# A change to a kernel

A Trainium2 kernel in raw Bass. Each change is traced through the code before it is run; then its result is given, and at the end why.

## The inputs

From the reference program:

~~~python
kernel_name = 'mk_flamingo_gated_d1_seqx_r4_7cdfb2'
~~~

The reference program's inputs, by name, type and shape:

~~~text
x: float32 [8, 512, 256]
ctx_512: float32 [8, 512, 128]
g_xattn: float32 [1]
g_ffn: float32 [1]
L0_xattn_Wq: float32 [256, 1024]
L0_xattn_Wk: float32 [128, 1024]
L0_xattn_Wv: float32 [128, 1024]
L0_xattn_Wo: float32 [1024, 256]
L0_xattn_bo: float32 [256]
L0_ffn_gate_w: float32 [8, 256]
L0_ffn_expert_w: float32 [8, 256, 256]
L0_ffn_expert_b: float32 [8, 256]
~~~

## The kernel

This version passes the check below. Parts that the changes do not touch are left out, as marked.

~~~python
import math
from contextlib import ExitStack
import concourse.bass as bass
from concourse import mybir
F32 = mybir.dt.float32
F32R = mybir.dt.float32r
F16 = mybir.dt.float16
ALU = mybir.AluOpType
ACT = mybir.ActivationFunctionType
AX = mybir.AxisListType
P = 128
BATCHES, TOKENS, DIM = 8, 512, 256
CTX, HEADS, HEAD = 128, 16, 64
INNER = HEADS * HEAD
EXPERTS = 8
TT = TOKENS // P
LC = DIM // P
PAIRS = HEADS // 2
HALVES = INNER // 512
EC = EXPERTS * DIM // 512
GROUP = 2
EPS = 1e-5
SCALE = HEAD ** -0.5
P_SHIFT = 7 * math.log(2.0)
V_RANGE = 30000.0
ROUNDS = PAIRS // GROUP
MT = TT // 2
HH = HEADS // HALVES
PRO, FIRST, LOOP, LAST, EPI = "pro", "first", "loop", "last", "epi"
def jobs_of(kind, h, t):
    jobs = []
    if h % 2 == 0 and t == 0:
        jobs.append(("k", (h + 2) // 2 % PAIRS))
    if h % 2 and t == TT - 1:
        jobs.append(("q", (h + 3) // 2 % PAIRS))
    if h % 2 and t == 2:
        jobs.append(("ot", (h - 3) // 2 % PAIRS))
    if h % 4 == 2 and t in (1, 3):
        jobs.append(("wo", (h - 6) // 4 % ROUNDS, t // 2))
    jobs += PLACED.get((h, t), [])
    absent = {FIRST: [("ot", PAIRS - 1)] + [("wo", ROUNDS - 1, j) for j in range(MT)] + EXPERT_JOBS,
              LOOP: [], LAST: NEXT_JOBS}[kind]
    return [name for name in jobs if name not in absent]
NEXT_JOBS = [("xt", 0), ("xt", 1), ("bound",), ("q", 0), ("k", 0)] + [("v", t, 0) for t in range(TT)] + [("q", 1)]
PLACED = {
    (0, 2): [("v", 0, 1)], (2, 2): [("v", 1, 1)], (4, 2): [("v", 2, 1)], (6, 2): [("v", 3, 1)],
    (4, 1): [("x2t", 0)], (4, 3): [("x2t", 1)], (5, 1): [("router",)], (6, 0): [("logits",)],
    (8, 1): [("gates",), ("expert", 0, 0)], (8, 2): [("expert", 0, 1)], (8, 3): [("bias", 0), ("bias", 1)],
    (9, 2): [("bound",)], (12, 1): [("xt", 0)], (12, 2): [("xt", 1)],
    (14, 2): [("v", 0, 0)], (15, 0): [("v", 1, 0)], (15, 1): [("v", 2, 0)], (15, 2): [("v", 3, 0)],
}
for _n in range(2, TT * EC):
    _h = 8 + _n // 2
    PLACED.setdefault((_h, (_n % 2) if _h % 2 else 3 * (_n % 2)), []).append(("expert", _n // EC, _n % EC))
SUMMED = [name for _at in sorted(PLACED) for name in PLACED[_at] if name[0] in ("bias", "expert")]
EXPERT_JOBS = [name for _at in sorted(PLACED) for name in PLACED[_at]
               if name[0] in ("x2t", "router", "logits", "gates", "bias", "expert")]
JOBS = {PRO: NEXT_JOBS, EPI: [("ot", PAIRS - 1)] + [("wo", ROUNDS - 1, j) for j in range(MT)] + EXPERT_JOBS}
for _kind in (FIRST, LOOP, LAST):
    JOBS[_kind] = [name for _h in range(HEADS) for _t in range(TT) for name in jobs_of(_kind, _h, _t)]
SPLIT = ("q", "k", "v", "xt", "ot", "x2t")
HI = {kind: [n for n in names if n[0] in SPLIT] for kind, names in JOBS.items()}
BANKS = 3
assert len(JOBS[LOOP]) % BANKS == 0
VALUES_SLOT = 2
ROW_UNIT = 3
LOGITS_AT = (6, 2)
ROUTE_SLOTS = [(6, 3), (7, 0), (7, 1), (7, 2), (7, 3), (8, 0)]
def maximum_at(kind, h, t):
    g, u = (h + 1, t + TT // 2) if t < TT // 2 else (h + 2, t - TT // 2)
    return (g, u) if g < HEADS or kind != LAST else None
def taken_in(kind, h, t):
    names = jobs_of(kind, *((h, t - 1) if t else (h - 1, TT - 1))) if (h, t) != (0, 0) else []
    return names + (jobs_of(kind, h, t) if (h, t) == (HEADS - 1, TT - 1) else [])
class Iteration:
    def __init__(self, kind, b):
        self.kind, self.b = kind, b
    def start(self, lists):
        n = {kind: len(names) for kind, names in lists.items()}
        return {PRO: 0, FIRST: n[PRO], LOOP: (self.b - 1) * n[LOOP] + (n[PRO] + n[FIRST]),
                LAST: n[PRO] + n[FIRST] + (BATCHES - 2) * n[LOOP],
                EPI: n[PRO] + n[FIRST] + (BATCHES - 2) * n[LOOP] + n[LAST]}[self.kind]
    def done(self, lists, name):
        return self.start(lists) + (lists[self.kind].index(name) + 1)
    def done_before(self, lists, name):
        before = {FIRST: PRO, LOOP: LOOP, LAST: LOOP, EPI: LAST}[self.kind]
        return self.start(lists) - (len(lists[before]) - lists[before].index(name) - 1)
    def bank(self, name):
        start = len(JOBS[PRO]) + len(JOBS[FIRST]) if self.kind == LOOP else self.start(JOBS)
        return (start + JOBS[self.kind].index(name)) % BANKS
def build(nc, x, kv_t, g_xattn, g_ffn, wq, wk, wv, wo, bo, gate_t, expert_t, expert_b, out):
# ... lines 92 to 95 left out
    with ctx:
        def sb(name, shape, dt=F32):
            return ctx.enter_context(nc.sbuf_tensor(name, shape, dt))
        def bank(name):
            return ctx.enter_context(nc.psum_tensor(name, [P, 512], F32))
        def sem(name):
            return ctx.enter_context(nc.semaphore(name))
# ... lines 103 to 126 left out
        QA = sb("QA", [P, 4, TOKENS], F32R)
        QB = sb("QB", [P, 4, TOKENS], F32R)
        KA = sb("KA", [P, 4, TOKENS], F32R)
        KB = sb("KB", [P, 4, TOKENS], F32R)
        pf = sb("pf", [P, TT, TOKENS])
        p_s = sb("p_s", [P, 2, 2, TT, TOKENS], F16)
# ... lines 133 to 140 left out
        v_div = sb("v_div", [P, 1])
        v_mul = sb("v_mul", [P, 1])
        o_mul = sb("o_mul", [P, 1])
        rden = sb("rden", [P, TT])
# ... lines 145 to 156 left out
        MX = [bank("MX0"), bank("MX1")]
        ST = [bank("ST0"), bank("ST1")]
        MB = [bank(f"MB{n}") for n in range(BANKS)]
        PV = bank("PV")
        flat = p_s[:, :, :, :, :].rearrange("p a b c d -> p (a b c d)").bitcast(F32)
        stage_q = pf[:, :, :].rearrange("p a b -> p (a b)")
        stage_k, stage_v = flat[:, 0:INNER], flat[:, INNER:2 * INNER]
        late_stage = acc[:, :, :].rearrange("p t d -> p (t d)")
        wq_in, wk_in, wv_in, small_in = sem("wq_in"), sem("wk_in"), sem("wv_in"), sem("small_in")
        late_in = sem("late_in")
        w_hi, w_lo = sem("w_hi"), sem("w_lo")
        late_hi, late_lo = sem("late_hi"), sem("late_lo")
        const_pool, const_dve = sem("const_pool"), sem("const_dve")
        tanh_done = sem("tanh_done")
        x_in, kv_in = sem("x_in"), sem("kv_in")
        x_bias = sem("x_bias")
        ln1_step, ln1_var, ln1_rstd, ln1_done = sem("ln1_step"), sem("ln1_var"), sem("ln1_rstd"), sem("ln1_done")
        ln2_step, ln2_var, ln2_rstd, ln2_done = sem("ln2_step"), sem("ln2_var"), sem("ln2_rstd"), sem("ln2_done")
        kv_hi, kv_lo = sem("kv_hi"), sem("kv_lo")
        kmax_step, kmax_done = sem("kmax_step"), sem("kmax_done")
        scale_step, scale_done, o_mul_done = sem("scale_step"), sem("scale_done"), sem("o_mul_done")
        job_ready, job_hi, job_free = sem("job_ready"), sem("job_hi"), sem("job_free")
        q_dup = [sem("q_dup0"), sem("q_dup1")]
        k_dup = [sem("k_dup0"), sem("k_dup1")]
        max_ready, max_free = sem("max_ready"), sem("max_free")
        st_ready, st_free = sem("st_ready"), sem("st_free")
        p_hi, p_lo = sem("p_hi"), sem("p_lo")
        pv_ready, den_ready, o_ready = sem("pv_ready"), sem("den_ready"), sem("o_ready")
        lg_shift, lg_exp, comb_ready = sem("lg_shift"), sem("lg_exp"), sem("comb_ready")
        gate_step, sum_step = sem("gate_step"), sem("sum_step")
        y_out = sem("y_out")
        block = ctx.enter_context(nc.Block())
        def max_count(b, h, t):
            return b * (HEADS * TT) + (h * TT + t + 1)
        def st_unit(b, h, t):
            last = isinstance(b, int) and (b, h) == (BATCHES - 1, HEADS - 1)
            return h * (TT + 1) + (t if t < ROW_UNIT or last else t + 1)
        def st_count(b, h, t):
            return b * (HEADS * (TT + 1)) + (st_unit(b, h, t) + 2)
        def st_bank(b, h, t):
            return ST[(st_unit(b, h, t) + 1) % 2]
        def row_unit(h):
            return (h - 1) * (TT + 1) + ROW_UNIT
        def row_count(b, h):
            if h == 0 and isinstance(b, int) and b == 0:
                return 1
            return b * (HEADS * (TT + 1)) + (row_unit(h) + 2)
        def row_bank(h):
            return ST[(row_unit(h) + 1) % 2]
        def half_count(b, h, j):
            return b * (HEADS * 2) + (h * 2 + j + 1)
        def head_count(b, h):
            return b * HEADS + (h + 1)
        def dup_count(b, p):
            return 16 * (b * (PAIRS // 2) + (p // 2 + 1))
# ... lines 212 to 216 left out
        def late_raw(n):
            return late_stage.rearrange("p (c n) -> p c n", c=4) if n < 2 else late_stage
        CONST_POOL = EXPERTS + 5
        CONST_DVE = 4
        def run(engine, step=None, slot=None, before=None, after=None):
            def turn(it):
                if before:
                    before(it)
                for h in range(HEADS):
                    if step:
                        step(it, h)
                    for t in range(TT if slot else 0):
                        slot(it, h, t)
                if after:
                    after(it)
            turn(Iteration(FIRST, 0))
            with engine.Fori(1, BATCHES - 1) as b:
                turn(Iteration(LOOP, b))
            turn(Iteration(LAST, BATCHES - 1))
        @block.sync
        def _(sp):
# ... lines 238 to 248 left out
            def copy(it, name):
                kind, p = name
                heads = slice(2 * (p % 2), 2 * (p % 2) + 2)
                dst, src, copied = ((QB[0:HEAD, heads, :], QA[0:HEAD, heads, :], q_dup) if kind == "q" else
                                    (KA[HEAD:P, heads, :], KA[0:HEAD, heads, :], k_dup))
                sp.wait_ge(job_hi, it.done(HI, name))
                sp.dma_start(dst.bitcast(F32), src.bitcast(F32)).then_inc(copied[p % 2], 16)
            for name in [name for name in JOBS[PRO] if name[0] in "qk"]:
                copy(Iteration(PRO, 0), name)
            def before(it):
                if it.kind != LAST:
                    sp.wait_ge(kmax_step, it.b + 1)
                    sp.wait_ge(kv_hi, it.b + 1)
                    sp.wait_ge(kv_lo, it.b + 1)
                    sp.dma_start(kvin[:, :], kv_v[:, bass.ds(it.b + 1, 1), :].rearrange("c a k -> c (a k)"))\
                      .then_inc(kv_in, 16)
            def step(it, h):
                if it.kind == FIRST and h < len(late):
                    if h:
                        sp.wait_ge(late_lo, h)
                    sp.dma_start(late_raw(h), late[h][0]).then_inc(late_in, 16)
                for t in range(TT):
                    for name in jobs_of(it.kind, h, t):
                        if name[0] in "qk":
                            copy(it, name)
                if h == 5 and it.kind != LAST:
                    sp.wait_ge(ln1_done, it.b + 1)
                    sp.wait_ge(x_bias, it.b + 1)
                    sp.dma_start(xin[:, :, :], x_v[:, bass.ds(it.b * TT + TT, TT), :]).then_inc(x_in, 16)
            def after(it):
                if it.kind != FIRST:
                    store(it)
            def store(it):
                m = it.b - 1
                sp.wait_ge(job_free, it.done(JOBS, SUMMED[-1]) + BANKS)
                sp.dma_start(out_v[:, bass.ds(m * TT, TT), :], acc[:, :, :]).then_inc(y_out, 16)
            run(sp, step, before=before, after=after)
            store(Iteration(EPI, BATCHES))
            sp.wait_ge(y_out, 16 * BATCHES + 16)
        @block.gpsimd
        def _(pool):
            pool.memset(ident[:, :], 0.0).then_inc(const_pool, 1)
            for e in range(EXPERTS):
                pool.memset(order[:, e:e + 1], float(EXPERTS - e)).then_inc(const_pool, 1)
            pool.memset(minus_half[:, :], -0.5).then_inc(const_pool, 1)
            pool.memset(v_s[:, 0, :, :, HEAD:HEAD + 1], 1.0).then_inc(const_pool, 1)
            pool.memset(v_s[:, 1, :, :, HEAD:HEAD + 1], 0.0).then_inc(const_pool, 1)
            pool.wait_ge(const_pool, EXPERTS + 4)
            pool.affine_select(out=ident[:, :], in_=ident[:, :], compare_op=ALU.not_equal, fill=1.0, base=0,
                               pattern=[[-1, P]], channel_multiplier=1).then_inc(const_pool, 1)
            def power(n, var, rstd_done):
                pool.wait_ge(var, n)
                pool.tensor_tensor(rstd[:, :], ve[:, :], minus_half[:, :], ALU.pow).then_inc(rstd_done, 1)
            power(1, ln1_var, ln1_rstd)
            def step(it, h):
                for j in range(2):
                    pool.wait_ge(p_hi, half_count(it.b, h, j))
                    pool.tensor_tensor(p_s[:, h % 2, 1, 2 * j:2 * j + 2, :], pf[:, 2 * j:2 * j + 2, :],
                                       p_s[:, h % 2, 0, 2 * j:2 * j + 2, :], ALU.subtract).then_inc(p_lo, 1)
                    if (h, j) == (3, 0) and it.kind != FIRST:
                        power(it.b, ln2_var, ln2_rstd)
                if it.kind == FIRST and h < len(late):
                    pool.wait_ge(late_hi, h + 1)
                    pool.tensor_tensor(late[h][2], late_raw(h), late[h][1].bitcast(F32), ALU.subtract)\
                        .then_inc(late_lo, 1)
                if h == 3:
                    pool.wait_ge(x_in, 16 * it.b + 16)
                    if it.kind == FIRST:
                        pool.wait_ge(const_dve, CONST_DVE)
                    else:
                        pool.wait_ge(job_free, it.done(JOBS, ("wo", ROUNDS - 1, MT - 1)) + BANKS)
                    pool.tensor_tensor(x2[:, :, :], xin[:, :, :],
                                       bo_t[:, :].unsqueeze(1).broadcast_to([P, TT, DIM]), ALU.add)\
                        .then_inc(x_bias, 1)
                if h == 10 and it.kind != LAST:
                    power(it.b + 2, ln1_var, ln1_rstd)
            run(pool, step)
            power(BATCHES, ln2_var, ln2_rstd)
        @block.scalar
        def _(act):
            act.wait_ge(kv_in, 16)
            act.activation(kv_s[:, 0, :], kvin[:, :], ACT.Copy).then_inc(kv_hi, 1)
            act.wait_ge(wq_in, 16)
            act.activation(wq_s[:, 0, :, :], stage_q.rearrange("p (c n) -> p c n", c=LC), ACT.Copy).then_inc(w_hi, 1)
            act.wait_ge(wk_in, 16)
            act.activation(wk_s[:, 0, :], stage_k, ACT.Copy).then_inc(w_hi, 1)
            act.wait_ge(wv_in, 16)
            act.activation(wv_s[:, 0, :], stage_v, ACT.Copy).then_inc(w_hi, 1)
            act.wait_ge(small_in, 5 * 16)
            act.activation(gt_s[:, 0, :, :], gt_f[:, :, :], ACT.Copy).then_inc(w_hi, 1)
            act.activation(tg[:, :], gates[:, :], ACT.Tanh).then_inc(tanh_done, 1)
            def take_hi(it, name):
                act.wait_ge(job_ready, it.done(JOBS, name))
                m = MB[it.bank(name)]
                kind = name[0]
                if kind in ("q", "k"):
                    dst, s = (QA if kind == "q" else KA), 2 * (name[1] % 2)
                    act.activation(dst[0:HEAD, s, :], m[0:HEAD, :], ACT.Copy)
                    last = act.activation(dst[0:HEAD, s + 1, :], m[HEAD:P, :], ACT.Copy)
                elif kind == "xt":
                    last = act.activation(xt_s[:, 0, name[1], :], m[:, :], ACT.Copy)
                elif kind == "x2t":
                    last = act.activation(x2t_s[:, 0, name[1], :], m[:, :], ACT.Copy)
                elif kind == "ot":
                    last = act.activation(ot_s[:, 0, name[1] % GROUP, :], m[:, :], ACT.Copy)
                else:
                    _, t, g = name
                    act.wait_ge(scale_done, it.b + 1 if g or it.kind == PRO else it.b + 2)
                    last = act.activation(v_s[:, 0, t, g * HH:(g + 1) * HH, 0:HEAD],
                                          m[:, :].rearrange("p (h d) -> p h d", d=HEAD), ACT.Copy,
                                          scale=v_mul[:, 0:1])
                last.then_inc(job_hi, 1)
            def take_row(b, h):
                act.wait_ge(st_ready, row_count(b, h))
                act.activation(QB[HEAD:HEAD + 1, h % 4, :], row_bank(h)[HEAD:HEAD + 1, :], ACT.Copy)\
                   .then_inc(st_free, 1)
            pro = Iteration(PRO, 0)
            for name in HI[PRO]:
                take_hi(pro, name)
            take_row(0, 0)
            def slot(it, h, t):
                b, kind = it.b, it.kind
                if (h, t) == (HEADS - 3, 0) and kind != LAST:
                    act.wait_ge(kv_in, 16 * b + 32)
                    act.wait_ge(job_ready, it.done(JOBS, ("k", PAIRS - 1)))
                    act.activation(kv_s[:, 0, :], kvin[:, :], ACT.Copy).then_inc(kv_hi, 1)
                if t == ROW_UNIT and (h + 1 < HEADS or kind != LAST):
                    take_row(b, h + 1)
                act.wait_ge(st_ready, st_count(b, h, t))
                if t % 2 == 0:
                    act.wait_ge(p_lo, half_count(b, h - 1, t // 2) + 2)
                act.activation(pf[:, t, :], st_bank(b, h, t)[:, :], ACT.Exp, bias=P_SHIFT, scale=SCALE)\
                   .then_inc(st_free, 1)
                for name in taken_in(kind, h, t):
                    if name[0] in SPLIT:
                        take_hi(it, name)
                if kind != FIRST and (h, t) == LOGITS_AT:
                    logit_exp(b - 1)
                if t % 2 == 1:
                    act.wait_ge(st_free, st_count(b, h, t) + 2)
                    if t == 1:
                        act.wait_ge(pv_ready, head_count(b, h - 2) + 2)
                    act.activation(p_s[:, h % 2, 0, t - 1:t + 1, :], pf[:, t - 1:t + 1, :], ACT.Copy)\
                       .then_inc(p_hi, 1)
                if kind == FIRST and t == TT - 1 and h < len(late):
                    act.wait_ge(late_in, 16 * (h + 1))
                    act.activation(late[h][1], late_raw(h), ACT.Copy).then_inc(late_hi, 1)
            def logit_exp(m):
                act.wait_ge(lg_shift, m + 1)
                act.activation(prob[:, :, :], logit[:, :, :], ACT.Exp).then_inc(lg_exp, 1)
            run(act, slot=slot)
            for name in HI[EPI]:
                take_hi(Iteration(EPI, BATCHES), name)
            logit_exp(BATCHES - 1)
        @block.vector
        def _(dve):
            dve.memset(ones[:, :], 1.0).then_inc(job_free, BANKS)
            dve.memset(rden[:, :], 0.0).then_inc(max_free, 2)
            dve.memset(r1[:, :], 0.0).then_inc(st_free, 2)
            dve.memset(r2[:, :], 0.0).then_inc(p_lo, 2)
            dve.memset(ve[:, :], 0.0).then_inc(pv_ready, 2)
            dve.memset(rstd[:, :], 0.0).then_inc(o_ready, 1)
            dve.memset(p2[:, :, :], 0.0).then_inc(y_out, 16)
            dve.memset(KB[HEAD:HEAD + 1, :, :].bitcast(F32), 1.0).then_inc(const_dve, 1)
            def statistics(src, n, count, var):
                for t in range(TT):
                    last = dve.bn_stats(stats[:, t, :], src[:, t, :])
                last.then_inc(n, 1)
                dve.wait_ge(n, count)
                dve.memset(ve[:, :], 0.0)
                for t in range(TT):
                    last = dve.bn_aggr(mv[:, t, :], stats[:, t, :])
                last.then_inc(n, 1)
                dve.wait_ge(n, count + 1)
                dve.tensor_scalar(ve[:, :], mv[:, :, 1], EPS, None, ALU.add).then_inc(var, 1)
            def apply(src, rstd_done, count, done):
                dve.wait_ge(rstd_done, count)
                for t in range(TT):
                    last = dve.tensor_scalar(xn[:, t, :], src[:, t, :], mv[:, t, 0:1], rstd[:, t:t + 1],
                                             ALU.subtract, ALU.mult)
                last.then_inc(done, 1)
            def bound(b):
                dve.wait_ge(kv_in, 16 * b + 16)
                dve.tensor_reduce(kmax[:, 0:1], kvin[:, :], AX.X, ALU.max, apply_absolute_value=True)\
                   .then_inc(kmax_step, 1)
                dve.wait_ge(kmax_step, b + 1)
                dve.tensor_tensor(kmax[:, 1:2], kmax[:, 0:1], wv_max[:, :], ALU.mult).then_inc(kmax_done, 1)
            def scale(b, m):
                dve.tensor_scalar(v_div[:, :], m[:, 0:1], 1.0 / V_RANGE, 1e-30, ALU.mult, ALU.max)\
                   .then_inc(scale_step, 1)
                dve.wait_ge(scale_step, b + 1)
                dve.reciprocal(v_mul[:, :], v_div[:, :]).then_inc(scale_done, 1)
                dve.wait_ge(scale_done, b + 1)
            def context_lo(b):
                dve.wait_ge(kv_hi, b + 1)
                dve.tensor_tensor(kv_s[:, 1, :], kvin[:, :], kv_s[:, 0, :].bitcast(F32), ALU.subtract)\
                   .then_inc(kv_lo, 1)
            def take(it, name):
                m = MB[it.bank(name)]
                kind = name[0]
                if kind not in SPLIT:
                    dve.wait_ge(job_ready, it.done(JOBS, name))
                if kind == "wo":
                    _, r, j = name
                    if r == 0 and j == 0:
                        dve.wait_ge(x_bias, it.b + 1)
                    if r == ROUNDS - 1 and j == 0:
                        dve.wait_ge(late_lo, len(late))
                        dve.wait_ge(y_out, 16 * it.b)
                    dst = acc if r == ROUNDS - 1 else x2
                    last = dve.scalar_tensor_tensor(dst[:, 2 * j:2 * j + 2, :], m[:, :].rearrange("p (a n) -> p a n", a=2),
                                                    tg[:, 0:1], x2[:, 2 * j:2 * j + 2, :], ALU.mult, ALU.add)
                elif kind == "bound":
                    b = 0 if it.kind == PRO else it.b + 1
                    scale(b, m)
                    last = dve.tensor_copy(rden[:, 0:1], v_mul[:, :])
                elif kind in ("router", "gates"):
                    last = dve.tensor_copy(comb_t, m[0:EXPERTS, :])
                elif kind == "logits":
                    last = dve.tensor_copy(m1[:, :, :], m[:, 0:TT * EXPERTS].rearrange("p (t e) -> p t e", t=TT))
                elif kind == "bias":
                    j = name[1]
                    dve.wait_ge(job_free, it.done(JOBS, SUMMED[SUMMED.index(name) - 1]) + BANKS)
                    last = dve.tensor_tensor(acc[:, 2 * j:2 * j + 2, :], m[:, :].rearrange("p (a n) -> p a n", a=2),
                                             acc[:, 2 * j:2 * j + 2, :], ALU.add)
                elif kind == "expert":
                    _, t, e = name
                    if (t, e) == (0, 0):
                        dve.wait_ge(comb_ready, it.b)
                    else:
                        dve.wait_ge(job_free, it.done(JOBS, SUMMED[SUMMED.index(name) - 1]) + BANKS)
                    for i in range(2):
                        last = dve.scalar_tensor_tensor(acc[:, t, :], m[:, DIM * i:DIM * (i + 1)],
                                                        comb[:, t, 2 * e + i:2 * e + i + 1], acc[:, t, :],
                                                        ALU.mult, ALU.add)
                        if i == 0:
                            last.then_inc(sum_step, 1)
                            dve.wait_ge(sum_step, (it.b - 1) * (TT * EC) + (t * EC + e + 1))
                if kind not in SPLIT:
                    last.then_inc(job_free, 1)
                    return
                dve.wait_ge(job_hi, it.done(HI, name))
                if kind == "q":
                    s = 2 * (name[1] % 2)
                    for i in range(2):
                        last = dve.tensor_tensor(QA[HEAD:P, s + i, :], m[HEAD * i:HEAD * i + HEAD, :],
                                                 QA[0:HEAD, s + i, :].bitcast(F32), ALU.subtract)
                elif kind == "k":
                    s = 2 * (name[1] % 2)
                    for i in range(2):
# ... lines 499 to 506 left out
                elif kind == "ot":
                    s = name[1] % GROUP
                    last = dve.tensor_tensor(ot_s[:, 1, s, :], m[:, :], ot_s[:, 0, s, :].bitcast(F32), ALU.subtract)
                else:
                    _, t, g = name
                    last = dve.scalar_tensor_tensor(v_s[:, 1, t, g * HH:(g + 1) * HH, 0:HEAD],
                                                    m[:, :].rearrange("p (h d) -> p h d", d=HEAD), v_mul[:, 0:1],
                                                    v_s[:, 0, t, g * HH:(g + 1) * HH, 0:HEAD],
                                                    ALU.mult, ALU.subtract)
                last.then_inc(job_free, 1)
            def maximum(b, h, t):
                dve.wait_ge(max_ready, max_count(b, h, t))
                dve.tensor_reduce(nmax[:, h % 2, t:t + 1], MX[t % 2][:, :], AX.X, ALU.max, negate=True)\
                   .then_inc(max_free, 1)
            def normalise(b, h):
                heads = PV[:, 0:TT * (HEAD + 1)].rearrange("p (t d) -> p t d", t=TT)
                dve.wait_ge(pv_ready, head_count(b, h) + 2)
                dve.reciprocal(rden[:, :], heads[:, :, HEAD]).then_inc(den_ready, 1)
                dve.wait_ge(den_ready, head_count(b, h))
                side, col = h % HEADS // 2 % 2, HEAD * (h % 2)
                dve.scalar_tensor_tensor(o_n[:, side, :, col:col + HEAD], heads[:, :, 0:HEAD], o_mul[:, 0:1],
                                         rden[:, :].unsqueeze(2).broadcast_to([P, TT, HEAD]),
                                         ALU.mult, ALU.mult).then_inc(o_ready, 1)
            dve.wait_ge(x_in, 16)
            statistics(xin, ln1_step, 1, ln1_var)
# ... lines 532 to 539 left out
            dve.tensor_tensor(wv_s[:, 1, :], stage_v, wv_s[:, 0, :].bitcast(F32), ALU.subtract).then_inc(w_lo, 1)
            dve.tensor_reduce(wv_max[:, :], stage_v, AX.X, ALU.max, apply_absolute_value=True).then_inc(const_dve, 1)
            dve.wait_ge(const_dve, 2)
            bound(0)
# ... lines 544 to 548 left out
            dve.wait_ge(tanh_done, 1)
            dve.tensor_scalar(bo_t[:, :], bo_t[:, :], tg[:, 0:1], None, ALU.mult).then_inc(const_dve, 1)
            pro = Iteration(PRO, 0)
            for n, name in enumerate(JOBS[PRO]):
                take(pro, name)
                if name == ("k", 0):
# ... lines 555 to 557 left out
                maximum(0, 1, t)
            def outputs_scale(b):
                dve.wait_ge(scale_done, b + 1)
                dve.tensor_copy(o_mul[:, :], v_div[:, :]).then_inc(o_mul_done, 1)
                dve.wait_ge(o_mul_done, b + 1)
            def slot(it, h, t):
                b, kind = it.b, it.kind
                taken = taken_in(kind, h, t)
                first_split = min([n for n, name in enumerate(taken) if name[0] in SPLIT], default=len(taken))
                if t == VALUES_SLOT + 1 and (h >= 1 or kind != FIRST):
                    if h == 1:
                        outputs_scale(b)
                    normalise(b, h - 1)
                for name in taken[:first_split]:
                    take(it, name)
                if maximum_at(kind, h, t):
                    maximum(b, *maximum_at(kind, h, t))
                for name in taken[first_split:]:
                    take(it, name)
                if ("logits",) in taken:
                    route(it, 0)
                if kind != FIRST:
                    if (h, t) in ROUTE_SLOTS:
                        route(it, 1 + ROUTE_SLOTS.index((h, t)))
                    if (h, t) == (3, 0):
                        dve.wait_ge(job_free, it.done(JOBS, ("wo", ROUNDS - 1, MT - 1)) + BANKS)
                        second_norm(b - 1)
                    if (h, t) == (3, 3):
                        apply(acc, ln2_rstd, b, ln2_done)
                if kind != LAST:
                    if (h, t) == (8, 3):
                        bound(b + 1)
                    if (h, t) == (10, 1):
                        dve.wait_ge(x_in, 16 * b + 32)
# ... lines 592 to 596 left out
            def second_norm(m):
                statistics(acc, ln2_step, 2 * m + 1, ln2_var)
            GATE_STEPS = 17
            def over(v):
                return v[:, :].unsqueeze(2).broadcast_to([P, TT, EXPERTS])
            def route(it, part):
                m = it.b - 1
                n = [(0, 1, 4, 7, 10, 13, 16)[part]]
                def then(ins):
                    n[0] += 1
                    ins.then_inc(gate_step, 1)
                    dve.wait_ge(gate_step, m * GATE_STEPS + n[0])
                def candidates(src):
                    then(dve.tensor_reduce(r1[:, :], src[:, :, :], AX.X, ALU.max))
                    then(dve.tensor_tensor(w1[:, :, :], src[:, :, :], over(r1), ALU.is_equal))
                    then(dve.tensor_tensor(w1[:, :, :], w1[:, :, :],
                                           order[:, :].unsqueeze(1).broadcast_to([P, TT, EXPERTS]), ALU.mult))
                def first(mask):
                    then(dve.tensor_reduce(r1[:, :], w1[:, :, :], AX.X, ALU.max))
                    then(dve.tensor_tensor(mask[:, :, :], w1[:, :, :], over(r1), ALU.is_equal))
                if part == 0:
                    dve.wait_ge(job_free, it.done(JOBS, ("logits",)) + BANKS)
                    then(dve.tensor_reduce(r1[:, :], m1[:, :, :], AX.X, ALU.max, negate=True))
                    dve.tensor_tensor(logit[:, :, :], m1[:, :, :], over(r1), ALU.add).then_inc(lg_shift, 1)
                elif part == 1:
                    dve.wait_ge(lg_exp, m + 1)
                    then(dve.tensor_reduce(r1[:, :], prob[:, :, :], AX.X, ALU.add))
                    then(dve.reciprocal(r2[:, :], r1[:, :]))
                    then(dve.tensor_tensor(prob[:, :, :], prob[:, :, :], over(r2), ALU.mult))
                elif part == 2:
                    candidates(prob)
                elif part == 3:
                    first(m1)
                    then(dve.scalar_tensor_tensor(p2[:, :, :], m1[:, :, :], -2.0, prob[:, :, :], ALU.mult, ALU.add))
                elif part == 4:
                    candidates(p2)
                elif part == 5:
                    first(m2)
                    then(dve.tensor_tensor(m2[:, :, :], m1[:, :, :], m2[:, :, :], ALU.add))
                else:
                    then(dve.tensor_tensor(m2[:, :, :], prob[:, :, :], m2[:, :, :], ALU.mult))
                    assert n[0] == GATE_STEPS
                    dve.tensor_scalar(comb[:, :, :], m2[:, :, :], tg[:, 1:2], None, ALU.mult).then_inc(comb_ready, 1)
            run(dve, slot=slot)
            epi = Iteration(EPI, BATCHES)
            normalise(BATCHES - 1, HEADS - 1)
            for name in JOBS[EPI]:
                take(epi, name)
                if name == ("wo", ROUNDS - 1, MT - 1):
                    dve.wait_ge(job_free, epi.done(JOBS, name) + BANKS)
                    second_norm(BATCHES - 1)
                    apply(acc, ln2_rstd, BATCHES, ln2_done)
                if name == ("logits",):
                    for part in range(1 + len(ROUTE_SLOTS)):
                        route(epi, part)
        @block.tensor
        def _(pe):
            def parts(dst, terms):
                n = 3 * len(terms)
                k = 0
                for (s_hi, s_lo), (m_hi, m_lo) in terms:
                    for s, m in ((s_hi, m_hi), (s_hi, m_lo), (s_lo, m_hi)):
                        last = pe.matmul(dst, s, m, start=(k == 0), stop=(k == n - 1))
                        k += 1
                return last
            def tile(t):
                return slice(t * P, (t + 1) * P)
            def turned(bank_, src):
                for t in range(TT):
                    last = pe.transpose(bank_[:, tile(t)], src(t), ident[:, :])
                return last
            def produce(it, name):
# ... lines 669 to 671 left out
                if kind == "xt":
                    pe.wait_ge(ln1_done, it.b + 1 if it.kind == PRO else it.b + 2)
                elif kind == "ot":
                    p = name[1]
                    if p == PAIRS - 1:
                        pe.wait_ge(o_ready, head_count(it.b, -1) + 1)
                    else:
                        pe.wait_ge(o_ready, head_count(it.b, 2 * p + 1) + 1)
                elif kind == "wo":
                    pe.wait_ge(job_free, it.done(JOBS, ("ot", name[1] * GROUP + GROUP - 1)) + BANKS)
                    if it.kind == FIRST:
                        pe.wait_ge(late_lo, 2)
                elif kind == "k" and it.kind != PRO and name[1] == 0:
                    pe.wait_ge(kv_lo, it.b + 2)
                elif kind == "bound":
                    pe.wait_ge(kmax_done, 1 if it.kind == PRO else it.b + 2)
                elif kind == "x2t":
                    pe.wait_ge(ln2_done, it.b)
                elif kind in ("router", "logits"):
                    before = {"router": ("x2t", LC - 1), "logits": ("router",)}[kind]
                    pe.wait_ge(job_free, it.done(JOBS, before) + BANKS)
                elif kind == "gates":
                    pe.wait_ge(comb_ready, it.b)
                elif kind == "bias" and name[1] == 0:
                    pe.wait_ge(job_free, it.done(JOBS, ("gates",)) + BANKS)
                elif kind == "q" and it.kind != PRO and name[1] == 0:
                    pe.wait_ge(job_free, it.done(JOBS, ("xt", LC - 1)) + BANKS)
                pe.wait_ge(job_free, n)
                if kind == "xt":
                    c = name[1]
# ... lines 702 to 748 left out
            def maximum(b, h, t):
                s = h % 4
                pe.wait_ge(max_free, max_count(b, h, t))
                pe.matmul(MX[t % 2][:, :], QA[0:HEAD, s, tile(t)], KA[0:HEAD, s, :], start=True, stop=True)\
                  .then_inc(max_ready, 1)
            def row(b, h):
                pe.wait_ge(max_free, max_count(b, h, TT - 1) + 2)
                pe.wait_ge(st_free, row_count(b, h))
                for t in range(TT):
                    last = pe.matmul(row_bank(h)[:, tile(t)], nmax[:, h % 2, t:t + 1].broadcast_to([P, P]),
                                     ident_r[:, :], start=True, stop=True)
                last.then_inc(st_ready, 1)
            def scores(b, h, t):
                s = h % 4
                pe.wait_ge(st_free, st_count(b, h, t))
                pe.matmul(st_bank(b, h, t)[:, :], KA[:, s, tile(t)], QA[:, s, :], start=True, stop=False)
                pe.matmul(st_bank(b, h, t)[:, :], KB[0:HEAD + 1, s, tile(t)], QB[0:HEAD + 1, s, :],
                          start=False, stop=True).then_inc(st_ready, 1)
            def values(b, h):
                pe.wait_ge(p_lo, half_count(b, h, 1) + 2)
                pe.wait_ge(o_ready, head_count(b, h))
                for t in range(TT):
                    for k in range(TT):
                        for n, (i, j) in enumerate(((0, 0), (0, 1), (1, 0))):
                            last = pe.matmul(PV[:, t * (HEAD + 1):(t + 1) * (HEAD + 1)],
                                             p_s[:, h % 2, i, k, tile(t)], v_s[:, j, k, h % HEADS, :],
                                             start=(k == 0 and n == 0), stop=(k == TT - 1 and n == 2))
                last.then_inc(pv_ready, 1)
            pe.wait_ge(const_pool, EXPERTS + 5)
            pro = Iteration(PRO, 0)
            for name in JOBS[PRO]:
                if name == ("q", 0):
                    pe.wait_ge(w_lo, 2)
                    pe.wait_ge(job_free, pro.done(JOBS, ("xt", LC - 1)) + BANKS)
                    pe.wait_ge(kv_lo, 1)
                if name == ("v", 0, 0):
                    pe.wait_ge(w_lo, 3)
                    pe.wait_ge(job_hi, pro.done(HI, ("k", 0)))
                    for t in range(TT):
                        maximum(0, 0, t)
                produce(pro, name)
            pe.wait_ge(job_hi, pro.done(HI, ("k", 0)))
            for t in range(TT // 2):
                maximum(0, 1, t)
            pe.wait_ge(const_dve, 3)
            row(0, 0)
            def slot(it, h, t):
                b, kind = it.b, it.kind
                p, ahead = h // 2, (h + 2) // 2 % PAIRS
                if h % 2 == 0 and t == 0:
                    pe.wait_ge(job_free, (it.done if p else it.done_before)(JOBS, ("k", p)) + BANKS)
                    pe.wait_ge(q_dup[p % 2], dup_count(b, p))
                    pe.wait_ge(k_dup[p % 2], dup_count(b, p))
                if h % 2 == 0 and t == TT // 2 and maximum_at(kind, h, t):
                    pe.wait_ge(job_hi, it.done(HI, ("k", ahead)))
                if t == 0:
                    pe.wait_ge(st_free, row_count(b, h) + 2)
                scores(b, h, t)
                if maximum_at(kind, h, t):
                    maximum(b, *maximum_at(kind, h, t))
                if t == VALUES_SLOT:
                    if h >= 1 or kind != FIRST:
                        values(b, h - 1)
                for name in jobs_of(kind, h, t):
                    produce(it, name)
                if t == ROW_UNIT - 1 and (h + 1 < HEADS or kind != LAST):
                    row(b, h + 1)
            run(pe, slot=slot)
            epi = Iteration(EPI, BATCHES)
            values(BATCHES - 1, HEADS - 1)
            for name in JOBS[EPI]:
                produce(epi, name)
def kernel(x, ctx_512, g_xattn, g_ffn, L0_xattn_Wq, L0_xattn_Wk, L0_xattn_Wv, L0_xattn_Wo, L0_xattn_bo,
           L0_ffn_gate_w, L0_ffn_expert_w, L0_ffn_expert_b):
    import numpy as np
    import concourse.bacc as bacc
    from concourse.bass_utils import run_bass_kernel_spmd
    nc = bacc.Bacc("TRN2", target_bir_lowering=False, num_devices=1)
    ins = {
        "x": x,
        "kv_t": np.asarray(ctx_512).transpose(0, 2, 1),
        "g_xattn": g_xattn,
        "g_ffn": g_ffn,
        "wq": L0_xattn_Wq, "wk": L0_xattn_Wk, "wv": L0_xattn_Wv, "wo": L0_xattn_Wo, "bo": L0_xattn_bo,
        "gate_t": np.asarray(L0_ffn_gate_w).T,
        "expert_t": np.asarray(L0_ffn_expert_w).transpose(2, 0, 1).reshape(DIM, EXPERTS * DIM),
        "expert_b": L0_ffn_expert_b,
    }
    ins = {n: np.ascontiguousarray(a) for n, a in ins.items()}
    aps = {n: nc.dram_tensor(n, a.shape, mybir.dt.from_np(a.dtype), kind="ExternalInput").ap()
           for n, a in ins.items()}
    out = nc.dram_tensor("out", (BATCHES, TOKENS, DIM), F32, kind="ExternalOutput").ap()
    build(nc, out=out, **aps)
    r = run_bass_kernel_spmd(nc, [ins], core_ids=[0])
    return r.results[0]["out"]
~~~

## The check

Each version is built for the chip and then run in the instruction-level simulator with its race detector on. The run must end, and the outputs must be finite and agree with the reference within bounds. A version can fail by a data race, a semaphore race, a deadlock, NaN or inf, wrong values, a read of memory that it has not written, or a refusal by the build. The simulator fills memory that was never written with NaN and refuses most reads of bytes that still belong to an earlier tile.

## Change 1, to the kernel above

~~~diff
--- before.py
+++ after.py
@@ -43,7 +43,7 @@
     return [name for name in jobs if name not in absent]
 NEXT_JOBS = [("xt", 0), ("xt", 1), ("bound",), ("q", 0), ("k", 0)] + [("v", t, 0) for t in range(TT)] + [("q", 1)]
 PLACED = {
-    (0, 2): [("v", 0, 1)], (2, 2): [("v", 1, 1)], (4, 2): [("v", 2, 1)], (6, 2): [("v", 3, 1)],
+    (0, 3): [("v", 0, 1)], (2, 2): [("v", 1, 1)], (4, 2): [("v", 2, 1)], (6, 2): [("v", 3, 1)],
     (4, 1): [("x2t", 0)], (4, 3): [("x2t", 1)], (5, 1): [("router",)], (6, 0): [("logits",)],
     (8, 1): [("gates",), ("expert", 0, 0)], (8, 2): [("expert", 0, 1)], (8, 3): [("bias", 0), ("bias", 1)],
     (9, 2): [("bound",)], (12, 1): [("xt", 0)], (12, 2): [("xt", 1)],
@@ -62,7 +62,7 @@
 HI = {kind: [n for n in names if n[0] in SPLIT] for kind, names in JOBS.items()}
 BANKS = 3
 assert len(JOBS[LOOP]) % BANKS == 0
-VALUES_SLOT = 2
+VALUES_SLOTS = (2, 3)
 ROW_UNIT = 3
 LOGITS_AT = (6, 2)
 ROUTE_SLOTS = [(6, 3), (7, 0), (7, 1), (7, 2), (7, 3), (8, 0)]
@@ -174,7 +174,7 @@
         ln2_step, ln2_var, ln2_rstd, ln2_done = sem("ln2_step"), sem("ln2_var"), sem("ln2_rstd"), sem("ln2_done")
         kv_hi, kv_lo = sem("kv_hi"), sem("kv_lo")
         kmax_step, kmax_done = sem("kmax_step"), sem("kmax_done")
-        scale_step, scale_done, o_mul_done = sem("scale_step"), sem("scale_done"), sem("o_mul_done")
+        scale_done, o_mul_done = sem("scale_done"), sem("o_mul_done")
         job_ready, job_hi, job_free = sem("job_ready"), sem("job_hi"), sem("job_free")
         q_dup = [sem("q_dup0"), sem("q_dup1")]
         k_dup = [sem("k_dup0"), sem("k_dup1")]
@@ -302,7 +302,7 @@
             power(1, ln1_var, ln1_rstd)
             def step(it, h):
                 for j in range(2):
-                    pool.wait_ge(p_hi, half_count(it.b, h, j))
+                    pool.wait_ge(p_hi, max_count(it.b, h, 2 * j + 1))
                     pool.tensor_tensor(p_s[:, h % 2, 1, 2 * j:2 * j + 2, :], pf[:, 2 * j:2 * j + 2, :],
                                        p_s[:, h % 2, 0, 2 * j:2 * j + 2, :], ALU.subtract).then_inc(p_lo, 1)
                     if (h, j) == (3, 0) and it.kind != FIRST:
@@ -379,24 +379,28 @@
                     act.wait_ge(p_lo, half_count(b, h - 1, t // 2) + 2)
                 act.activation(pf[:, t, :], st_bank(b, h, t)[:, :], ACT.Exp, bias=P_SHIFT, scale=SCALE)\
                    .then_inc(st_free, 1)
+                if t:
+                    probabilities(b, h, t - 1)
+                elif h or kind != FIRST:
+                    probabilities(b, h - 1, TT - 1)
                 for name in taken_in(kind, h, t):
                     if name[0] in SPLIT:
                         take_hi(it, name)
                 if kind != FIRST and (h, t) == LOGITS_AT:
                     logit_exp(b - 1)
-                if t % 2 == 1:
-                    act.wait_ge(st_free, st_count(b, h, t) + 2)
-                    if t == 1:
-                        act.wait_ge(pv_ready, head_count(b, h - 2) + 2)
-                    act.activation(p_s[:, h % 2, 0, t - 1:t + 1, :], pf[:, t - 1:t + 1, :], ACT.Copy)\
-                       .then_inc(p_hi, 1)
                 if kind == FIRST and t == TT - 1 and h < len(late):
                     act.wait_ge(late_in, 16 * (h + 1))
                     act.activation(late[h][1], late_raw(h), ACT.Copy).then_inc(late_hi, 1)
+            def probabilities(b, h, t):
+                act.wait_ge(st_free, st_count(b, h, t) + 2)
+                if t == 0:
+                    act.wait_ge(pv_ready, head_count(b, h - 2) + 2)
+                act.activation(p_s[:, h % 2, 0, t, :], pf[:, t, :], ACT.Copy).then_inc(p_hi, 1)
             def logit_exp(m):
                 act.wait_ge(lg_shift, m + 1)
                 act.activation(prob[:, :, :], logit[:, :, :], ACT.Exp).then_inc(lg_exp, 1)
             run(act, slot=slot)
+            probabilities(BATCHES - 1, HEADS - 1, TT - 1)
             for name in HI[EPI]:
                 take_hi(Iteration(EPI, BATCHES), name)
             logit_exp(BATCHES - 1)
@@ -433,12 +437,6 @@
                    .then_inc(kmax_step, 1)
                 dve.wait_ge(kmax_step, b + 1)
                 dve.tensor_tensor(kmax[:, 1:2], kmax[:, 0:1], wv_max[:, :], ALU.mult).then_inc(kmax_done, 1)
-            def scale(b, m):
-                dve.tensor_scalar(v_div[:, :], m[:, 0:1], 1.0 / V_RANGE, 1e-30, ALU.mult, ALU.max)\
-                   .then_inc(scale_step, 1)
-                dve.wait_ge(scale_step, b + 1)
-                dve.reciprocal(v_mul[:, :], v_div[:, :]).then_inc(scale_done, 1)
-                dve.wait_ge(scale_done, b + 1)
             def context_lo(b):
                 dve.wait_ge(kv_hi, b + 1)
                 dve.tensor_tensor(kv_s[:, 1, :], kvin[:, :], kv_s[:, 0, :].bitcast(F32), ALU.subtract)\
@@ -459,9 +457,7 @@
                     last = dve.scalar_tensor_tensor(dst[:, 2 * j:2 * j + 2, :], m[:, :].rearrange("p (a n) -> p a n", a=2),
                                                     tg[:, 0:1], x2[:, 2 * j:2 * j + 2, :], ALU.mult, ALU.add)
                 elif kind == "bound":
-                    b = 0 if it.kind == PRO else it.b + 1
-                    scale(b, m)
-                    last = dve.tensor_copy(rden[:, 0:1], v_mul[:, :])
+                    last = dve.tensor_scalar(v_div[:, :], m[:, 0:1], 1.0 / V_RANGE, 1e-30, ALU.mult, ALU.max)
                 elif kind in ("router", "gates"):
                     last = dve.tensor_copy(comb_t, m[0:EXPERTS, :])
                 elif kind == "logits":
@@ -486,6 +482,10 @@
                             dve.wait_ge(sum_step, (it.b - 1) * (TT * EC) + (t * EC + e + 1))
                 if kind not in SPLIT:
                     last.then_inc(job_free, 1)
+                    if kind == "bound":
+                        dve.wait_ge(job_free, it.done(JOBS, name) + BANKS)
+                        dve.reciprocal(v_mul[:, :], v_div[:, :]).then_inc(scale_done, 1)
+                        dve.wait_ge(scale_done, 1 if it.kind == PRO else it.b + 2)
                     return
                 dve.wait_ge(job_hi, it.done(HI, name))
                 if kind == "q":
@@ -564,10 +564,10 @@
                 b, kind = it.b, it.kind
                 taken = taken_in(kind, h, t)
                 first_split = min([n for n, name in enumerate(taken) if name[0] in SPLIT], default=len(taken))
-                if t == VALUES_SLOT + 1 and (h >= 1 or kind != FIRST):
-                    if h == 1:
+                if t == 0 and (h >= 2 or kind != FIRST):
+                    if h == 2:
                         outputs_scale(b)
-                    normalise(b, h - 1)
+                    normalise(b, h - 2)
                 for name in taken[:first_split]:
                     take(it, name)
                 if maximum_at(kind, h, t):
@@ -639,6 +639,7 @@
                     dve.tensor_scalar(comb[:, :, :], m2[:, :, :], tg[:, 1:2], None, ALU.mult).then_inc(comb_ready, 1)
             run(dve, slot=slot)
             epi = Iteration(EPI, BATCHES)
+            normalise(BATCHES - 1, HEADS - 2)
             normalise(BATCHES - 1, HEADS - 1)
             for name in JOBS[EPI]:
                 take(epi, name)
@@ -764,16 +765,18 @@
                 pe.matmul(st_bank(b, h, t)[:, :], KA[:, s, tile(t)], QA[:, s, :], start=True, stop=False)
                 pe.matmul(st_bank(b, h, t)[:, :], KB[0:HEAD + 1, s, tile(t)], QB[0:HEAD + 1, s, :],
                           start=False, stop=True).then_inc(st_ready, 1)
-            def values(b, h):
-                pe.wait_ge(p_lo, half_count(b, h, 1) + 2)
-                pe.wait_ge(o_ready, head_count(b, h))
-                for t in range(TT):
+            def values(b, h, half):
+                if half == 0:
+                    pe.wait_ge(p_lo, half_count(b, h, 1) + 2)
+                    pe.wait_ge(o_ready, head_count(b, h))
+                for t in range(half * TT // 2, (half + 1) * TT // 2):
                     for k in range(TT):
                         for n, (i, j) in enumerate(((0, 0), (0, 1), (1, 0))):
                             last = pe.matmul(PV[:, t * (HEAD + 1):(t + 1) * (HEAD + 1)],
                                              p_s[:, h % 2, i, k, tile(t)], v_s[:, j, k, h % HEADS, :],
                                              start=(k == 0 and n == 0), stop=(k == TT - 1 and n == 2))
-                last.then_inc(pv_ready, 1)
+                if half:
+                    last.then_inc(pv_ready, 1)
             pe.wait_ge(const_pool, EXPERTS + 5)
             pro = Iteration(PRO, 0)
             for name in JOBS[PRO]:
@@ -806,16 +809,16 @@
                 scores(b, h, t)
                 if maximum_at(kind, h, t):
                     maximum(b, *maximum_at(kind, h, t))
-                if t == VALUES_SLOT:
-                    if h >= 1 or kind != FIRST:
-                        values(b, h - 1)
+                if t in VALUES_SLOTS and (h or kind != FIRST):
+                    values(b, h - 1, VALUES_SLOTS.index(t))
                 for name in jobs_of(kind, h, t):
                     produce(it, name)
                 if t == ROW_UNIT - 1 and (h + 1 < HEADS or kind != LAST):
                     row(b, h + 1)
             run(pe, slot=slot)
             epi = Iteration(EPI, BATCHES)
-            values(BATCHES - 1, HEADS - 1)
+            for half in (0, 1):
+                values(BATCHES - 1, HEADS - 1, half)
             for name in JOBS[EPI]:
                 produce(epi, name)
 def kernel(x, ctx_512, g_xattn, g_ffn, L0_xattn_Wq, L0_xattn_Wk, L0_xattn_Wv, L0_xattn_Wo, L0_xattn_bo,
~~~

### Trace

1. The hunks in order.
- `PLACED`: `("v", 0, 1)` moves from (0,2) to (0,3).
- `VALUES_SLOTS = (2, 3)` replaces `VALUES_SLOT`.
- Semaphore `scale_step` goes.
- Pool: the `p_hi` wait counts slots, not halves.
- ACT: the paired fp16 copy becomes `probabilities`, one copy per slot, one slot late, plus one tail call. Touches `pf`, `p_s`, `st_free`, `pv_ready`, `p_hi`.
- DVE: `scale` goes. `bound` becomes a `tensor_scalar` counted on `job_free`, then a reciprocal on `scale_done`. The `rden[:, 0:1]` copy goes.
- DVE: `normalise(b, h - 2)` at t=0, `outputs_scale` at h=2, one extra `normalise` in the tail.
- PE: `values` is split over slots 2 and 3. `pv_ready` comes from the second half.

2. Job order. Around (0,3) the loop list runs k at (0,0), v at (0,3), ot at (1,2). Before, v stood at (0,2), with nothing between. The indices in `JOBS` and `HI`, and the `MB` banks, are therefore unchanged. `SUMMED` holds only bias and expert, so it does not move.

3. Does v(0,1) overwrite `v_s` that is still being read? It writes heads 8 to 15 at k=0. Head 15 of the previous batch is read by `values(b, -1, 0)` at (0,2) and half 1 at (0,3). In PE slot (0,3) `values` stands before `produce`, and the Trainium skill's TensorE page states that matmuls start and complete in program order. ACT writes only after `act.wait_ge(job_ready, it.done(JOBS, name))`, which a later matmul raises. Ordered. Head 8 first reads it at slot (9,2).

4. `p_hi` counts. ACT increments once per (h,t), in order. At batch 0, h=0, the copy for t=1 brings 2; Pool j=0 waits `max_count(0,0,1)` = 2, and j=1 waits 4. At batch 3, h=5, j=1: 192+20+4 = 216, the increment of (5,3). At the end, 7·64+64 = 512, which the tail call supplies. Each target matches.

5. `st_free` inside `probabilities`. It starts at 2, `take_row(0, 0)` makes 3, and unit 0's exp makes 4. `st_count(0,0,0) + 2` = 4. At batch start the call is `probabilities(b, -1, 3)`: the unit is -5+4 = -1, so the target is 80b+3. The previous batch's (15,3) is unit 79, giving 80(b-1)+83, the same number. In the tail, the `last` clause of `st_unit` drops a row: unit 78, target 560+80+2 = 642, and the exp brings 560+78+4 = 642. The one later exp already issued only raises the value. ACT is FIFO and the sole incrementer after the initial 2, so a value identifies its exp.

6. `pf` reuse. Exp (h,0) writes `pf[:, 0]` after `p_lo` ≥ half (h-1,0), whose Pool op waited for hi copies 0 and 1. The pending copy of (h-1,3) reads `pf[:, 3]`, another slice. Exp (h,2) waits for half (h-1,1), which needs copy (h-1,3), issued at ACT (h,0). That is earlier on ACT, so there is no cycle. For h=0 in batch 0 the targets are 1 and 2, met by the initial 2.

7. `p_s` reuse. Copy (h,0) runs at slot (h,1) and waits `head_count(b, h - 2) + 2`. For h=2 that is 3, raised by half 1 of `values` for head 0 at PE (1,3). Targets for h=0 and h=1 in batch 0 are 1 and 2, met by the initial increment. Copies 1 to 3 follow on the blocked queue, and Pool's low half follows `p_hi`. With h=-1, `h % 2` is 1, head 15's buffer. Every write follows the last read.

8. PE halves. `half * TT // 2` gives t 0,1 then 2,3. Each 65-column group completes its 12 matmuls before the next starts. A later `start` clears bits over PV's bank, but a complete group accumulates no more; data stays, as the Trainium skill's PSUM page states. DVE reads PV only after `pv_ready` from half 1, and the next half 0 waits `o_ready`. No PV overlap.

9. Is there a cycle through `o_ready`? `values(b, h-1, 0)` at PE (h,2) needs `head_count(b, h-1)` = 16b+h. That means `normalise(h-2)` is done, which is now at DVE (h,0) and needs `pv_ready` from PE (h-1,3). It also needs Pool half (h-1,1), from ACT (h,0), whose score was issued at PE (h,0). `row` at (h,2) needs maxima taken at DVE (h,1). All edges point backwards in slots.

10. `ot` jobs. At h=3, t=2, ot 0 waits `o_ready` ≥ 3; `normalise(1)` at DVE (3,0) gives 3. At h=1, ot 7 needs 16b+1, given by `normalise(b, -1)` at (1,0). Its side is 15//2%2 = 1 and its column 64, correct. Could `o_n` be overwritten early? Head 2p+4 is normalised at (2p+6,0), while DVE took ot p at (2p+3,3). Ordered on DVE.

11. Output scaling. `outputs_scale` at (2,0) precedes `normalise(b, 0)`. `normalise(b, -2)` at (0,0) and `normalise(b, -1)` at (1,0) still read the old `o_mul`. `v_div` is next rewritten when bound is taken at (9,3). Correct batch each time.

12. `bound`. `last` raises `job_free`, then `dve.wait_ge(job_free, it.done(JOBS, name) + BANKS)` stands before the reciprocal, so the dependent read is separated as the Trainium skill's VectorE page demands. `scale_done` becomes 1 in the prologue and b+2 later, the values that ACT waits for. Releasing the bank before the reciprocal is harmless: `v_div` is in SBUF. Older v jobs with g=1 finished by (6,3), where DVE waited `job_hi`. The dropped copy fed only a scratch `rden`, which `normalise` rewrites whole. In the printed lines nothing else names `scale_step`, `scale` or `VALUES_SLOT`.

13. Pool's later halves. Half (h,1) now follows ACT (h+1,0), so `power` at h=10 fires later. Where DVE waits for that result is left out. Should it be as early as (10,2) or (10,3), scores (11,0) still need only maxima taken at DVE (10,1), and `produce` at (10,3) needs banks of k and the expert of (10,0), both taken at (10,1). No cycle. At h=3, `power` needs ACT (3,2), while DVE waits only at (3,3). The late weights: ACT (h,3) waits `late_in`, SP waits Pool step h-1, and that needs ACT (h,0). This is backwards too.

14. Tail. PE `values(15)` needs `o_ready` ≥ 128; `normalise(14)` in the tail makes 1+127 = 128. `normalise(15)` makes 129, which EPI's ot waits for. ACT's tail copy stands before `HI[EPI]`, so `p_lo` can arrive. For `rden`, the second tail reciprocal waits on a `pv_ready` that follows the first's `o_ready`.

15. Operands: ACT copies SBUF fp32 to SBUF fp16, and DVE reads one PSUM input; both are legal forms already in this code. Nothing found fails. The riskiest access is the v(0,1) write into `v_s` beside half 1 of `values`, closed by PE order and the `job_ready` wait. The forecast is a pass, with small doubt for the left-out lines.

Verdict before the run: it passes the check (chance of passing: 91 in 100).

### Result

The version passed the check.

## Why change 1 passed

A near version failed with a data race:

~~~text
RaceCondition: Single-core race (core 0)
WRITE(rden) without proper synchronization with prior op WRITE(rden) which is DVE instruction #143, but this WRITE is only synchronized with DVE instructions through #142.
Prior Instruction I-2528 : DVE TensorCopy wait:S[scale_done]>=2 out=[dt.float32@rden_set:[[4, 128], [1, 1]]] in=[dt.float32@v_mul_set:[[1, 128], [1, 1]]]  update:S[job_free]++1
Current Instruction I-2530 : DVE Reciprocal wait:S[pv_ready]>=11 out=[dt.float32@rden_set:[[4, 128], [1, 4]]] in=[dt.float32@PV_set+64:[[512, 128], [65, 4]]]  update:S[den_ready]++1
~~~

From that version to this one:

~~~diff
--- before.py
+++ after.py
@@ -175,5 +175,5 @@
         kv_hi, kv_lo = sem("kv_hi"), sem("kv_lo")
         kmax_step, kmax_done = sem("kmax_step"), sem("kmax_done")
-        scale_step, scale_done, o_mul_done = sem("scale_step"), sem("scale_done"), sem("o_mul_done")
+        scale_done, o_mul_done = sem("scale_done"), sem("o_mul_done")
         job_ready, job_hi, job_free = sem("job_ready"), sem("job_hi"), sem("job_free")
         q_dup = [sem("q_dup0"), sem("q_dup1")]
@@ -438,10 +438,4 @@
                 dve.wait_ge(kmax_step, b + 1)
                 dve.tensor_tensor(kmax[:, 1:2], kmax[:, 0:1], wv_max[:, :], ALU.mult).then_inc(kmax_done, 1)
-            def scale(b, m):
-                dve.tensor_scalar(v_div[:, :], m[:, 0:1], 1.0 / V_RANGE, 1e-30, ALU.mult, ALU.max)\
-                   .then_inc(scale_step, 1)
-                dve.wait_ge(scale_step, b + 1)
-                dve.reciprocal(v_mul[:, :], v_div[:, :]).then_inc(scale_done, 1)
-                dve.wait_ge(scale_done, b + 1)
             def context_lo(b):
                 dve.wait_ge(kv_hi, b + 1)
@@ -464,7 +458,5 @@
                                                     tg[:, 0:1], x2[:, 2 * j:2 * j + 2, :], ALU.mult, ALU.add)
                 elif kind == "bound":
-                    b = 0 if it.kind == PRO else it.b + 1
-                    scale(b, m)
-                    last = dve.tensor_copy(rden[:, 0:1], v_mul[:, :])
+                    last = dve.tensor_scalar(v_div[:, :], m[:, 0:1], 1.0 / V_RANGE, 1e-30, ALU.mult, ALU.max)
                 elif kind in ("router", "gates"):
                     last = dve.tensor_copy(comb_t, m[0:EXPERTS, :])
@@ -491,4 +483,8 @@
                 if kind not in SPLIT:
                     last.then_inc(job_free, 1)
+                    if kind == "bound":
+                        dve.wait_ge(job_free, it.done(JOBS, name) + BANKS)
+                        dve.reciprocal(v_mul[:, :], v_div[:, :]).then_inc(scale_done, 1)
+                        dve.wait_ge(scale_done, 1 if it.kind == PRO else it.b + 2)
                     return
                 dve.wait_ge(job_hi, it.done(HI, name))
~~~

The easiest place to break was `rden` once `normalise(b, h - 2)` moved to t=0. The near version still ended the bound job with `last = dve.tensor_copy(rden[:, 0:1], v_mul[:, :])`, taken at (9,3). The next `rden` write is the reciprocal at (10,0), which waits only for `pv_ready` ≥ 11 (head 8: 9+2). PE raises that from `values` of head 8 at (9,3), and nothing there follows the bound copy. The message names exactly this pair: TensorCopy, then Reciprocal, ordered only through #142.

This version removes that write. The bound job now raises `job_free` from `last = dve.tensor_scalar(v_div[:, :], m[:, 0:1], 1.0 / V_RANGE, 1e-30, ALU.mult, ALU.max)`. After the initial memset, the printed `rden` writes are the reciprocals, and each waits for a `pv_ready` that follows the previous `o_ready`. The `v_div` to `v_mul` dependency, which `scale_step` closed before, is now closed by `dve.wait_ge(job_free, it.done(JOBS, name) + BANKS)`.

The passing kernel has the same copy, but its next reciprocal stands at (10,3). Likely the order came through PE: before `values` at (10,2), PE's `maximum` waits through `max_free` for the reduction that DVE makes at (10,0), after the copy. The bound's bank is also reused before that, by wo at (10,1) in the first batch and by the expert of (10,0) in the loop; the produce wait's `n` is left out.

The rule, from the message: off TensorE, two same-engine writes of the same bytes need a wait or an explicit drain between them. The VectorE page asks for a semaphore on a same-engine read-after-write; it prints none for two writes.

On a chip. No chip run of this version is shown, and a pass in the simulator leaves that open.

The trace in hindsight. Step 12 decided it: it follows the `job_free` wait before the reciprocal and notes that the `rden` copy is gone. It treats that copy as scratch and does not see the write-after-write it would have caused, so the removal's purpose was missed. Step 15 names the `v_s` write as riskiest; the near run points at `rden` instead.

Step 5 is false in "The one later exp already issued": in the tail no exp follows that of (15,3), and at slot t=3 `take_row` also increments before the exp. The count conclusion stands.

Step 13 rested on left-out DVE lines; the pass settles its doubt for the simulator.

To carry over. When a write or read moves to another slot on an engine, list every writer of its buffer, scratch copies included, and check that the moved instruction's wait is raised after the previous one.
